# A change to a kernel

A Trainium2 kernel in raw Bass. Each change is traced through the code before it is run; then its result is given, and at the end why.

## The inputs

From the reference program:

~~~python
kernel_name = 'mk_lm_tower_d1_tok_ids768_r4_3e7bb3'
~~~

The reference program's inputs, by name, type and shape:

~~~text
x: int32 [64, 128]
fside_BSS_adj_cooc: float32 [64, 128, 128]
itok_BS_1_30519: int32 [64, 128]
fside_BSS_adj_het: float32 [64, 128, 128]
itok_BS_0_30521: int32 [64, 128]
fside_BSS_adj_isg: float32 [64, 128, 128]
itok_BS_1_30520: int32 [64, 128]
L0_tok_word_emb: float32 [30522, 192]
L0_tok_pos_emb: float32 [128, 192]
L0_tok_W_cooc: float32 [16, 192]
L0_tok_b_cooc: float32 [16]
L0_tok_W_het: float32 [16, 192]
L0_tok_b_het: float32 [16]
L0_tok_W_isg: float32 [16, 192]
L0_tok_b_isg: float32 [16]
L0_tok_W_proj: float32 [192, 240]
L0_tok_b_proj: float32 [192]
L0_tok_ln_gamma: float32 [192]
L0_tok_ln_beta: float32 [192]
L0_attn_w1: float32 [16, 3]
L0_attn_b1: float32 [16]
L0_attn_w2: float32 [16, 16]
L0_attn_b2: float32 [16]
L0_attn_w3: float32 [192, 16]
L0_attn_b3: float32 [192]
L0_attn_freq: float32 [16]
L0_attn_deltas_abs: float32 [192]
L0_attn_bias: float32 [192]
L0_ffn_Wr: float32 [8, 192]
L0_ffn_Wi: float32 [8, 768, 192]
L0_ffn_bi: float32 [8, 768]
L0_ffn_Wo: float32 [8, 192, 768]
L0_ffn_bo: float32 [8, 192]
~~~

## The kernel

This version passes the check below. Parts that the changes do not touch are left out, as marked.

~~~python
from contextlib import ExitStack
import concourse.bass as bass
from concourse import mybir
B, S, D = 64, 128, 192
V = 30522
GRAPHS, GD = 3, 16
E, F = 8, 768
D0 = 128
D1 = D - D0
PG = D1 + GRAPHS * GD
Q = 4
NQ = B // Q
FC = F // 128
WI, WO = 2 * F, FC * D
WE = WI + WO
UP, DOWN = WI + FC, WO + D
BLOB = UP + DOWN
XROW = 2 * D + 4
TS = 256
NT = (2 * B * S + E * (TS - 1)) // TS
NC = NT * TS // 128
CC = 8
NCH = D // CC
RING = 4
KG = GRAPHS * Q
QG = 4
GRP = QG * Q
NG = NQ // QG
XR = D // D1
HC = D // 2
PIECES = ((0, 8), (8, 24), (32, 32))
GROUPS = ((0, 32), (32, 32))
HALF = B // 2
RXN = 4
W3 = 3
WB = 2
ROUNDS = -(-NT // WB)
AHEAD = 3
RX = 4
TG = 16
TB = B // TG
PICKS = 2 * TB
ID_0 = float((127 + 7 - B) * S)
NFFT = 2 * S
EPS_TOK, EPS_LN = 1e-12, 1e-5
TWO_PI = 6.283185307179586
# ... lines 47 to 49 left out
MAGIC = 12582912.0
SPARE = TS
def tower(nc, t, out):
    fp32, bf16, i32, u32 = mybir.dt.float32, mybir.dt.bfloat16, mybir.dt.int32, mybir.dt.uint32
    ALU, ACT, AX = mybir.AluOpType, mybir.ActivationFunctionType, mybir.AxisListType
    ctx = ExitStack()
    with ctx:
        def sb(name, shape, dt=fp32):
            return ctx.enter_context(nc.sbuf_tensor(name, shape, dt))
        def sem(name):
            return ctx.enter_context(nc.semaphore(name))
        def repeat(ap, at, n):
            dims = [list(d) for d in ap.ap]
            dims.insert(at, [0, n])
            return bass.AP(tensor=ap.tensor, offset=ap.offset, ap=dims)
        def reverse(ap):
            dims = [list(d) for d in ap.ap]
            step, n = dims[-1]
            dims[-1] = [-step, n]
            return bass.AP(tensor=ap.tensor, offset=ap.offset + step * (n - 1), ap=dims)
        def after(eng, semaphore, value):
            if not isinstance(value, int) or value > 0:
                eng.wait_ge(semaphore, value)
        def steps(eng, n, body, first=1, last=0):
            for it in range(first):
                body(it)
            with eng.Fori(first, n - last) as it:
                body(it)
            for it in range(n - last, n):
                body(it)
        out_rows = out[0:B * S, :].rearrange("(b s) d -> b s d", s=S)
        kpad_d = nc.dram_tensor("kpad_d", (D, NFFT), fp32).ap()
        xtab_d = nc.dram_tensor("xtab_d", (B * S, XROW // 2), fp32).ap()
        blob_d = nc.dram_tensor("blob_d", (E, 128, BLOB), fp32).ap()
        def parts(room):
            up_w, down_w = room[:, 0:UP], room[:, UP:BLOB]
            return (up_w[:, 0:WI // 2].bitcast(bf16), up_w[:, WI // 2:WI].bitcast(bf16), up_w[:, WI:UP],
                    down_w[:, 0:WO // 2].bitcast(bf16), down_w[:, WO // 2:WO].bitcast(bf16), down_w[:, WO:DOWN])
        ident = sb("ident", [128, 128])
        identb = sb("identb", [128, 128], bf16)
        tri = sb("tri", [128, 128], bf16)
        ones_b = sb("ones_b", [128, 128], bf16)
        zero_f = sb("zero_f", [128, 2, D])
        iota_f = sb("iota_f", [128, 256])
        iota_r = sb("iota_r", [128, NC, 2], bf16)
# ... lines 95 to 97 left out
        cs = sb("cs", [128, 2, KG])
        ids_i = sb("ids_i", [128, 1 + GRAPHS, B], i32)
        wp0 = sb("wp0", [128, D])
        wp1 = sb("wp1", [PG, D])
# ... lines 102 to 109 left out
        filt = sb("filt", [128, 2, 4])
        net = sb("net", [16, 16 + D + 3 + 16 + S])
        w2T, w3T, net_cols = net[:, 0:16], net[:, 16:16 + D], net[:, 16 + D:19 + D]
        w1T, net_z = net[0:3, 19 + D:35 + D], net[0:3, 35 + D:35 + D + S]
        kT = sb("kT", [128, 2, NFFT])
        emb_g = sb("emb_g", [128, 2, Q, D])
        ev_g = sb("ev_g", [128, 2, GRAPHS, Q, D])
        adj_s = sb("adj_s", [128, 2, GRAPHS, Q, 128])
        gt_s = sb("gt_s", [128, 2, KG])
        xt0 = sb("xt0", [128, 2, Q * 128])
        xt1 = sb("xt1", [128, 2, Q * 128])
        ys = sb("ys", [128, 2, Q, D])
        stats = sb("stats", [128, GRP, 6])
        mv = sb("mv", [128, GRP, 2])
        rs = sb("rs", [128, 3, HALF])
        ln1 = sb("ln1", [128, Q])
        ln2 = sb("ln2", [128, 2, 2, Q])
        ln3 = sb("ln3", [128, 2, B])
        Hs = sb("Hs", [128, B, D])
        start = Hs[:, B - 8:B, :].rearrange("p b d -> p (b d)")
        share_w = Hs[:, B - 9, 0:128]
        pos, bproj = start[:, 0:D], start[:, D:2 * D]
        posT0, posT1 = start[:, 2 * D:2 * D + 128], start[0:D1, 2 * D + 128:2 * D + 256]
        dec = start[:, 2 * D + 256:2 * D + 512].rearrange("p (c t) -> p c t", c=2)
        sinb = start[0:16, 2 * D + 512:2 * D + 1152].rearrange("p (n t) -> p n t", n=5)
        U_room = sb("U", [128, max(D * B, B * XROW // 2)])
        U = U_room[:, 0:D * B]
        Ut = U.rearrange("p (c b) -> p c b", b=B)
        wst = sb("wst", [128, WE])
        blob = sb("blob", [128, BLOB])
        xrow_f = U_room[:, 0:B * XROW // 2].rearrange("p (b x) -> p b x", b=B)
# ... lines 141 to 154 left out
        def carve(n):
            at[0] += n
            assert at[0] <= 2 * GRAPHS * Q * D
            return rt[:, at[0] - n:at[0]]
        xn = carve(2 * Q * D).rearrange("p (a q d) -> p a q d", a=2, q=Q)
        def xn_of(i):
            return xn[:, i % RXN, :, :] if i % RXN < 2 else emb_g[:, i % RXN - 2, :, :]
        oh = carve(2 * E * B).rearrange("p (k b e) -> p k b e", k=2, e=E)
        sl = carve(E * B).rearrange("p (b e) -> p b e", e=E)
        ohb = sb("ohb", [128, E * B], bf16)
        cum = sb("cum", [128, E * B], bf16)
        def of_group(room, g):
            first, n = GROUPS[g]
            return room[:, E * first:E * (first + n)].rearrange("p (e b) -> p e b", e=E)
        cnt = carve(4 * E).rearrange("p (a e) -> p a e", a=4)
        slot = carve(2 * B)
        sloti = carve(3 * 2 * B).bitcast(i32).rearrange("p (a k b) -> p a k b", a=3, k=2)
        slq = sb("slq", [128, TG, 2, TB], bf16)
        slp = sb("slp", [128, TG, 2, TB], bf16)
        cnti = sb("cnti", [128, 2, E], i32)
        row_k = sb("row_k", [128, NC])
        row_o = carve(NC)
        id_f = carve(NC)
        id_g = sb("id_g", [128, NC], i32)
        id_s = sb("id_s", [128, NC], i32)
        eidr = carve(1)
        eid = sb("eid", [1, NT], i32)
        tp = old_adj[:, 0:2 * CC * 128].rearrange("p (a c t) -> p a c t", a=2, c=CC)
        seg = wst[:, 1600:1600 + E * HALF].rearrange("p (e b) -> p e b", e=E)
# ... lines 184 to 186 left out
        def sums(i):
            return bank[5 + i // 2][:, (i % 2) * NC:(i % 2 + 1) * NC]
# ... lines 189 to 191 left out
        def carve_h(n):
            at_h[0] += n
            assert at_h[0] <= D * B
            return flat[:, at_h[0] - n:at_h[0]]
# ... lines 196 to 203 left out
        bank = [ctx.enter_context(nc.psum_tensor(f"bank{i}", [128, 512], fp32)) for i in range(8)]
# ... lines 205 to 218 left out
        ev_in = [[sem(f"ev_in{p}{j}") for j in range(GRAPHS)] for p in range(2)]
        pool_turn = sem("pool_turn")
        sp_turn = sem("sp_turn")
        summed = sem("summed")
        colsum = sem("colsum")
        cs_ready = sem("cs_ready")
        emb_t = sem("emb_t")
        xt_ready = sem("xt_ready")
        gvec = sem("gvec")
        gt_ready = sem("gt_ready")
        gfeat = sem("gfeat")
        gfeat_ready = sem("gfeat_ready")
        proj = sem("proj")
        proj_read = sem("proj_read")
        ln_ready = sem("ln_ready")
        rows_done = sem("rows_done")
        moments_done = sem("moments_done")
        w_in = sem("w_in")
        w_hi = sem("w_hi")
        w_lo = sem("w_lo")
        w_out = sem("w_out")
        toep_in = [sem(f"toep_in{s}") for s in range(RING)]
        turned = sem("turned")
        conv = sem("conv")
        conv_read = sem("conv_read")
        rest_done = sem("rest_done")
        ln_done = sem("ln_done")
        hi_done = sem("hi_done")
        lo_done = sem("lo_done")
        xrow_out = sem("xrow_out")
        h_out = sem("h_out")
# ... lines 250 to 284 left out
        N_LOADS = 17
        def store_expert(eng, e):
            eng.wait_ge(w_lo, e + 1)
            eng.dma_start(blob_d[bass.ds(e, 1), :, :].rearrange("e p x -> p (e x)"), blob[:, :]).then_inc(w_out, 16)
        @block.sync
        def _(sp):
            n = [0]
            def load(dst, src):
                n[0] += 1
                sp.dma_start(dst, src).then_inc(loaded, 16)
# ... lines 295 to 316 left out
            def load_adj(i, p):
                for j in range(GRAPHS):
                    sp.dma_start(adj_s[:, p, j, :, :].rearrange("p r h -> p (r h)"),
                                 t["adj"][j][bass.ds(i * Q, Q), :, :].rearrange("b (c r) h -> (b c) (r h)", r=Q)).then_inc(adj_in[p], 16)
            def load_expert(e):
                sp.dma_start(wst[:, :], t["wsrc"][bass.ds(e, 1), :, :].rearrange("e p x -> p (e x)")).then_inc(w_in, 16)
                bi, bo = parts(blob)[2], parts(blob)[5]
                sp.dma_start(bi, t["bi"][bass.ds(e, 1), :, :].rearrange("e p x -> p (e x)")).then_inc(w_in, 16)
                sp.dma_start(bo,
                              t["bo"][bass.ds(e, 1), :, :].rearrange("e o x -> o (e x)").to_broadcast([128, D])).then_inc(w_in, 16)
            load_adj(0, 0)
            load_adj(1, 1)
            load_expert(0)
            with sp.Fori(0, NQ // 2 - 1) as it:
                for p in range(2):
                    sp.wait_ge(colsum, 2 * it + p + 1)
# ... lines 333 to 340 left out
            def load_toep(c, s):
                src = bass.AP(tensor=kpad_d.tensor, offset=c * (CC * NFFT), ap=[[1, 128], [NFFT, CC], [1, 128]])
                sp.dma_start(toep[:, s, :, :], src).then_inc(toep_in[s], 16)
            sp.wait_ge(gvec, NQ)
            for s in range(RING):
                load_toep(s, s)
# ... lines 347 to 351 left out
            def store_rows(g):
                sp.dma_start(out_rows[bass.ds(g * GRP, GRP), :, :].rearrange("b s d -> s b d"),
                             Hs[:, bass.ds(g * GRP, GRP), :]).then_inc(h_out, 16)
            def store_inputs(g):
                sp.wait_ge(wts_done, g // 2 + 1)
                sp.sem_inc(sp_turn, 1)
                sp.wait_ge(lo_done, QG * (g + 1))
                sp.sem_inc(sp_turn, 1)
                sp.dma_start(xtab_d[bass.ds(g * (GRP * S), GRP * S), :].rearrange("(b s) x -> s b x", s=S),
                             xrow_f[:, bass.ds(g * GRP, GRP), :]).then_inc(xrow_out, 16)
            sp.wait_ge(cast_done, 1)
            sp.dma_start(out[B * S:B * S + SPARE, :].rearrange("(a p) d -> p a d", a=2),
                         zero_f[:, :, :]).then_inc(h_out, 16)
            sp.wait_ge(conv_read, NCH)
            for g in range(NG):
# ... lines 367 to 372 left out
            def expert(q):
                return sp.value_load(eid[0:1, bass.ds(q, 1)], min_val=0, max_val=E - 1)
            def load_up(e, w):
                sp.dma_start(wbuf[w][:, 0:UP], blob_d[bass.ds(e, 1), :, 0:UP].rearrange("e p x -> p (e x)")).then_inc(wi_in[w], 16)
            def load_down(e, w):
                sp.dma_start(wbuf[w][:, UP:BLOB], blob_d[bass.ds(e, 1), :, UP:BLOB].rearrange("e p x -> p (e x)")).then_inc(wo_in[w], 16)
# ... lines 379 to 406 left out
        def _(pool):
            def gathers(i):
# ... lines 409 to 412 left out
                for b in range(Q):
                    pool.indirect_dma_start(emb_g[:, p, b, :], None, t["word_emb"],
                                            bass.IndirectOffsetOnAxis(ap=ids_i[:, 0, i * Q + b:i * Q + b + 1], axis=0)).then_inc(emb_in[p], 16)
                after(pool, gvec, i - 1)
                for j in range(GRAPHS):
                    landed = emb_in[p] if j < 2 else ev_in[p][0]
                    if j > 0:
                        pool.wait_ge(landed, 16 * Q * (i // 2 + 1))
                    for b in range(Q):
                        pool.indirect_dma_start(ev_g[:, p, j, b, :], None, t["word_emb"],
                                                bass.IndirectOffsetOnAxis(ap=ids_i[:, 1 + j, i * Q + b:i * Q + b + 1], axis=0)).then_inc(ev_in[p][j], 16)
            pool.wait_ge(ids_in, 16)
            for i in range(NQ):
                gathers(i)
            for c in range(D0 // CC, NCH):
# ... lines 428 to 430 left out
            def low(i):
                b = bass.ds(i * Q, Q)
                if i == 0:
                    pool.wait_ge(conv, NCH)
                turned_by = max(0, min(NQ, -(-((i + 1) * Q * XROW // 2 - 72 * B) // (Q * D1))))
                after(pool, xn_t, turned_by)
                rows, hi, lo = xn_of(i), xrow[:, b, 0:D], xrow[:, b, D:2 * D]
                pool.wait_ge(ln_done, i + 1)
                nc.gpsimd.tensor_copy(hi, rows).then_inc(hi_done, 1)
                pool.wait_ge(hi_done, i + 1)
                nc.gpsimd.tensor_tensor(lo[:, :, 0:D1], rows[:, :, D0:D], hi[:, :, D0:D], ALU.subtract)
                nc.gpsimd.tensor_tensor(lo[:, :, D1:D], rows[:, :, 0:D0], hi[:, :, 0:D0], ALU.subtract).then_inc(lo_done, 1)
            for i in range(NQ):
                low(i)
            def fetch(q):
                after(pool, hid, q - RX + 1)
                for h in range(2):
                    pool.indirect_dma_start(xg_f[:, q % RX, h, :], None, xtab_d,
                                            bass.IndirectOffsetOnAxis(ap=id_g[:, 2 * q + h:2 * q + h + 1], axis=0)).then_inc(xg_in[q % RX], 16)
            def add_rows(q):
                for h in range(2):
                    after(pool, scat[h], 16 * q)
                pool.wait_ge(yo_ready, q + 1)
                for h in range(2):
                    pool.indirect_dma_start(out, bass.IndirectOffsetOnAxis(ap=id_s[:, 2 * q + h:2 * q + h + 1], axis=0), yo[:, q % RX, h, :], None,
                                            compute_op=ALU.add).then_inc(scat[h], 16)
            pool.wait_ge(xrow_out, 16 * NG)
# ... lines 458 to 470 left out
        def _(pe):
            mm = nc.tensor.matmul
            pe.wait_ge(loaded, 16 * N_LOADS)
            mm(bank[7][0:16, 0:128], w1T, net_z, start=True, stop=True).then_inc(filt_step, 1)
            nc.tensor.transpose(bank[1][:, 0:128], pos[:, 0:D0], cst[:, 0:128])
            nc.tensor.transpose(bank[1][0:D1, 128:256], pos[:, D0:D], cst[:, 0:128]).then_inc(pos_t, 1)
            pe.wait_ge(pos_ts, 1)
            mm(bank[2][:, 0:D], posT0[:, :], wp0[:, :], start=True, stop=False)
            mm(bank[2][:, 0:D], posT1[:, :], wp1[0:D1, :], start=False, stop=True).then_inc(pos_t, 1)
            pe.wait_ge(cast_done, 1)
            for r in range(XR):
# ... lines 482 to 484 left out
            def filter_layer(n):
                pe.wait_ge(filt_in, n)
                if n == 1:
                    mm(bank[7][0:16, 128:256], w2T, sinb[:, 3, :], start=True, stop=True).then_inc(filt_step, 1)
                else:
                    mm(bank[7][:, 256:384], w3T[:, 0:D0], sinb[:, 4, :], start=True, stop=True)
                    mm(bank[7][0:D1, 384:512], w3T[:, D0:D], sinb[:, 4, :], start=True, stop=True).then_inc(filt_step, 1)
                    pe.wait_ge(kready, 2)
            def column_means(i, p):
                pe.wait_ge(summed, i + 1)
                after(pe, cs_ready, i)
                for j in range(GRAPHS):
                    k = p * KG + j * Q
                    last = mm(bank[0][:, k:k + Q], adj_s[:, p, j, 0, :], mean_w[:, :], start=True, stop=True)
                last.then_inc(colsum, 1)
            def turn_embeddings(it, i, p):
                after(pe, xt_ready, i)
                pe.wait_ge(emb_in[p], 16 * Q * (it + 1))
                for b in range(Q):
                    nc.tensor.transpose(bank[1][:, b * 128:(b + 1) * 128], emb_g[:, p, b, 0:D0], ident[:, :])
                    last = nc.tensor.transpose(bank[2][0:D1, b * 128:(b + 1) * 128], emb_g[:, p, b, D0:D], ident[:, :])
                last.then_inc(emb_t, 1)
            def graph_vectors(it, i, p):
                pe.wait_ge(cs_ready, i + 1)
                after(pe, gfeat_ready, i)
                for j in range(GRAPHS):
                    pe.wait_ge(ev_in[p][j], 16 * Q * (it + 1))
                    for b in range(Q):
                        k = j * Q + b
                        mm(bank[3][:, k:k + 1], ev_g[:, p, j, b, 0:D0], cs[:, p, k:k + 1], start=True, stop=True)
                        last = mm(bank[3][:, 16 + k:17 + k], ev_g[:, p, j, b, D - 128:D], cs[:, p, k:k + 1], start=True, stop=True)
                last.then_inc(gvec, 1)
            def graph_features(i):
                pe.wait_ge(gt_ready, i + 1)
                for j in range(GRAPHS):
                    for c in range(2):
                        last = mm(bank[3][:, 256:256 + Q], wg[:, c, j, :], gt_s[:, c, j * Q:(j + 1) * Q],
                                  start=j == 0 and c == 0, stop=j == GRAPHS - 1 and c == 1)
                last.then_inc(gfeat, 1)
            def project(i, p):
                after(pe, proj_read, i - 1)
                pe.wait_ge(gfeat_ready, i + 1)
                for b in range(Q):
                    ps = bank[4 + 2 * p + b // 2][:, (b % 2) * D:(b % 2 + 1) * D]
                    mm(ps, xt0[:, p, b * 128:(b + 1) * 128], wp0[:, :], start=True, stop=False)
                    last = mm(ps, xt1[0:PG, p, b * 128:(b + 1) * 128], wp1[:, :], start=False, stop=True)
                last.then_inc(proj, 1)
            def pair(it):
                for p in range(2):
                    i = 2 * it + p
                    opening = isinstance(it, int) and it == 0
                    turn_embeddings(it, i, p)
                    if not (isinstance(i, int) and i == NQ - 1):
                        column_means(i + 1, 1 - p)
                    graph_vectors(it, i, p)
                    graph_features(i)
                    if opening and p == 1:
                        filter_layer(2)
                    project(i, p)
                    if opening and p == 0:
                        filter_layer(1)
            column_means(0, 0)
            steps(pe, NQ // 2, pair, last=1)
            pe.wait_ge(rows_done, NQ)
            def chunk(it, s):
                c = it * RING + s
                pe.wait_ge(turned, c + 1)
                for k in range(CC):
                    n = 2 if k < CC - 1 else 1
                    last = mm(bank[6 + s % 2][:, k * B:(k + n) * B], tp[:, s % 2, k, :],
                              Ut[:, bass.ds(c * CC + k, n), :].rearrange("p c b -> p (c b)"), start=True, stop=True)
                last.then_inc(conv, 1)
            for s in range(RING):
                if s >= 2:
                    pe.wait_ge(conv_read, s - 1)
                chunk(0, s)
            with pe.Fori(1, NCH // RING) as it:
                for s in range(RING):
                    pe.wait_ge(conv_read, it * RING + s - 1)
                    chunk(it, s)
            def turn_quad(i):
                if i == 0:
                    pe.wait_ge(conv_read, NCH)
                after(pe, xnT_ready, i - 1)
                to = (bank[1], bank[2]) if i % 2 == 0 else (bank[5], bank[6])
                for h in range(Q // 2):
                    b = i * Q + 2 * h
                    if i == 0 and h == 0:
                        pe.wait_ge(rest_done, NCH - D0 // CC)
                    for c, part in enumerate((Hs[:, b, 0:D0], Hs[:, b + 1, 0:D0], rest_h[:, b:b + 2, :].rearrange("p b d -> p (b d)"))):
# ... lines 575 to 577 left out
            def score(i):
                p = i % 2
                g = next(k for k, (first, n) in enumerate(GROUPS) if i * Q < first + n)
                pe.wait_ge(xnT_ready, i + 1)
                after(pe, chosen, g - 1)
                for h in range(Q // 2):
                    at_h = (i * Q - GROUPS[g][0] + 2 * h) * E
                    for r in range(XR):
                        last = mm(bank[3 + g % 2][:, at_h:at_h + 128], xnT[:, p, XR * h + r, :], wr[:, r, :], start=r == 0, stop=r == XR - 1)
                last.then_inc(logits, 1)
            def rank(g):
                pe.wait_ge(hot_ready, g + 1)
                first, n = GROUPS[g]
                place = bank[7][:, E * first:E * (first + n)]
                by_row = lambda ap: ap.rearrange("p e b -> p b e")
                mm(place, tri[:, :], by_row(of_group(ohb, g)), start=True, stop=False)
                last = mm(place, ones_b[:, :], by_row(of_group(cum, g)), start=False, stop=g == 0)
                for k in range(g):
                    ends = of_group(cum, k)[:, :, GROUPS[k][1] - 1]
                    last = mm(place, ones_b[:, :], repeat(ends, 1, n), start=False, stop=k == g - 1)
                last = mm(bank[0][:, 0:E], ones_b[:, :], of_group(cum, g)[:, :, n - 1], start=g == 0, stop=g == len(GROUPS) - 1)
                last.then_inc(ranks, 1)
            pe.wait_ge(router_ready, 1)
            turn_quad(0)
            for i in range(NQ):
                if i + 1 < NQ:
                    turn_quad(i + 1)
                score(i)
            for g in range(len(GROUPS)):
                rank(g)
            pe.wait_ge(experts_at, 1)
            nc.tensor.transpose(bank[1][0:1, 0:128], eidr, ident[:, :]).then_inc(eid_turned, 1)
            zero_b = zero_f[:, 0, 0:64].bitcast(bf16)
            ramp = iota_r[:, :, :].rearrange("p n i -> p (n i)")[:, 0:2 * NC]
            for x in (5, 6):
                mm(bank[x][:, 0:2 * NC], zero_b, ramp, start=True, stop=False)
            for g in range(TG):
                pe.wait_ge(hot_p_ready, g + 1)
                pe.wait_ge(hot_s_ready, g + 1)
                for i in range(PICKS):
                    last = mm(sums(i % TB), hot_p[:, g % 2, i // 2, :, i % 2], hot_s[:, g % 2, i // 2, :, i % 2], start=False, stop=False)
                last.then_inc(pick_used, 1)
            for x in (5, 6):
                last = mm(bank[x][:, 0:2 * NC], zero_b, ramp, start=False, stop=True)
            last.then_inc(table, 1)
            pe.wait_ge(ids_done, 1)
            xT_ps = bank[0][:, :].bitcast(bf16)
            def turn_rows(q):
                pe.wait_ge(xg_in[q % RX], 32 * (q // RX + 1))
                for h in range(2):
                    for c in range(3):
                        last = nc.tensor.transpose(xT_ps[:, c * TS + h * 128:c * TS + h * 128 + 128],
                                                   xg[:, q % RX, h, c * 128:(c + 1) * 128], identb[:, :])
                last.then_inc(xg_t, 1)
            def up_tile(q):
# ... lines 633 to 637 left out
                for f in range(FC):
                    if f % 2 == 0:
                        after(pe, gelu, FC // 2 * (q - 1) + f // 2 + 1)
                    ps = bank[2 + f // 2][:, (f % 2) * TS:(f % 2 + 1) * TS]
                    a = slice(f * 128, (f + 1) * 128)
                    r = slice(F + f * 128, F + (f + 1) * 128)
                    mm(ps, hi[:, a], x0, start=True, stop=False)
                    mm(ps, hi[:, a], x2, start=False, stop=False)
                    mm(ps, lo[:, a], x0, start=False, stop=False)
                    mm(ps, hi[:, r], x1, start=False, stop=False)
                    last = mm(ps, lo[:, r], x1, start=False, stop=True)
                    if f % 2:
                        last.then_inc(up, 1)
            def down_tile(q):
# ... lines 652 to 654 left out
                pe.wait_ge(hid, q + 1)
                after(pe, biased, q - W3 + 1)
                for h in range(2):
                    ps = bank[5 + w][:, h * D:(h + 1) * D]
# ... lines 659 to 674 left out
        def _(act):
            f = nc.scalar.activation
            act.wait_ge(pos_t, 1)
            f(posT0[:, :], bank[1][:, 0:128], ACT.Copy)
            f(posT1[:, :], bank[1][0:D1, 128:256], ACT.Copy).then_inc(pos_ts, 1)
            def filter_sine(n):
                act.wait_ge(filt_arg, n + 1)
                f(sinb[:, 3 + n, :], sinb[:, 2, :], ACT.Sin).then_inc(filt_in, 1)
            def filter_decay():
                trow = cst[:, 512:640]
                f(dec[:, 0, :], trow, ACT.Exp, scale=filt[:, 0, 3:4])
                f(dec[0:D1, 1, :], trow[0:D1, :], ACT.Exp, scale=filt[0:D1, 1, 3:4]).then_inc(dec_done, 1)
            filter_sine(0)
            act.wait_ge(cast_done, 1)
            act.wait_ge(loaded, 16 * N_LOADS)
            def column_copy(i, p):
                act.wait_ge(colsum, i + 1)
                after(act, gvec, i - 1)
                f(cs[:, p, :], bank[0][:, p * KG:(p + 1) * KG], ACT.Copy).then_inc(cs_ready, 1)
            def embedding_copy(i, p):
                act.wait_ge(emb_t, i + 1)
                after(act, proj, i - 1)
                f(xt0[:, p, :], bank[1][:, :], ACT.Copy)
                f(xt1[0:D1, p, :], bank[2][0:D1, :], ACT.Copy).then_inc(xt_ready, 1)
            def graphs(i, p):
                act.wait_ge(gvec, i + 1)
                f(gt_s[:, 0, :], bank[3][:, 0:KG], ACT.Copy)
                f(gt_s[:, 1, :], bank[3][:, 16:16 + KG], ACT.Copy).then_inc(gt_ready, 1)
                act.wait_ge(gfeat, i + 1)
                f(xt1[D1:PG, p, :].rearrange("p (b s) -> p b s", b=Q), repeat(bank[3][D1:PG, 256:256 + Q], 2, 128), ACT.Relu,
                  bias=gbias[D1:PG, :]).then_inc(gfeat_ready, 1)
            def normal(i, p):
                act.wait_ge(ln_ready, i + 1)
                for b in range(Q):
                    last = f(Ut[:, :, bass.ds(i * Q + b, 1)].rearrange("p c b -> p (c b)"),
                             Hs[:, bass.ds(i * Q + b, 1), :].rearrange("p b d -> p (b d)"), ACT.Identity,
                             scale=ln2[:, p, 0, b:b + 1], bias=ln2[:, p, 1, b:b + 1])
                last.then_inc(rows_done, 1)
            def split_hi(e):
                act.wait_ge(w_in, 48 * (e + 1))
                f(parts(blob)[0], wst[:, 0:WI], ACT.Copy)
                f(parts(blob)[3], wst[:, WI:WE], ACT.Copy).then_inc(w_hi, 1)
            def pairs(it):
                for p in range(2):
                    i = 2 * it + p
                    embedding_copy(i, p)
                    if not (isinstance(i, int) and i == NQ - 1):
                        column_copy(i + 1, 1 - p)
                    graphs(i, p)
                    if isinstance(i, int) and i == 0:
                        filter_decay()
                        filter_sine(1)
                    if p:
                        split_hi(it)
                    if not (isinstance(i, int) and i == 0):
                        normal(i - 1, 1 - p)
                if not (isinstance(it, int) and it > 0):
                    store_expert(act, it)
            column_copy(0, 0)
            steps(act, NQ // 2, pairs, last=1)
            def turn(it, s):
                act.wait_ge(toep_in[s], 16 * (it + 1))
                after(act, conv, it * RING + s - 1)
                f(tp[:, s % 2, :, :], reverse(toep[:, s, :, :]), ACT.Copy).then_inc(turned, 1)
            turn(0, 0)
            turn(0, 1)
            normal(NQ - 1, 1)
            for s in range(2, RING):
                turn(0, s)
            with act.Fori(1, NCH // RING) as it:
                for s in range(RING):
                    turn(it, s)
            def seeds(k):
                first, n = PIECES[k]
                b = slice(first, first + n)
                act.wait_ge(var_ready, k + 1)
                f(seed[:, 1, b], seed[:, 0, b], ACT.Sqrt, scale=-2.0).then_inc(seed_ready, 1)
            def row_part(b):
                i = b // Q
                if b % Q == 0:
                    act.wait_ge(moments_done, next(k for k, (first, n) in enumerate(PIECES) if b < first + n) + 1)
                    after(act, lo_done, i - RXN + 1)
                last = f(xn_of(i)[:, b % Q, :], Hs[:, b, :], ACT.Identity, scale=ln3[:, 0, b:b + 1], bias=ln3[:, 1, b:b + 1])
                if b % Q == Q - 1:
                    last.then_inc(ln_done, 1)
            def turned_parts(i):
                p = i % 2
                src = (bank[1], bank[2]) if p == 0 else (bank[5], bank[6])
                act.wait_ge(xn_t, i + 1)
                after(act, logits, i - 1)
                f(xnT[:, p, 0:4, :], src[0][:, :].rearrange("p (c n) -> p c n", c=4), ACT.Copy)
                f(xnT[:, p, 4:6, :], src[1][:, 0:256].rearrange("p (c n) -> p c n", c=2), ACT.Copy).then_inc(xnT_ready, 1)
            def gap_exp(h):
                act.wait_ge(gap_ready, h + 1)
                b = slice(h * HALF, (h + 1) * HALF)
                f(wsm[:, 1, b], wsm[:, 0, b], ACT.Exp).then_inc(exp_done, 1)
            f(junk[:, :], mean_w[:, 0:1], ACT.Sqrt)
            done = 0
            for i in range(NQ):
                turned_parts(i)
                if i in (0, 5, 12):
                    seeds((0, 5, 12).index(i))
                if i == NQ - 1:
                    gap_exp(0)
                while done < min(3 * (i - 1), 8 + 3 * max(0, i - 6)):
# ... lines 780 to 786 left out
            for g in range(TG):
                act.wait_ge(hot_q_ready, g + 1)
                after(act, pick_used, g - 1)
                for k in range(2):
                    m = slice(k * TB // 2, (k + 1) * TB // 2)
                    last = f(hot_s[:, g % 2, m, :, :], hot_q[:, g % 2, m, :, :], ACT.Copy, scale=powers[:, k, g:g + 1])
                last.then_inc(hot_s_ready, 1)
            act.wait_ge(h_out, 16 * (NG + 1))
            def hidden(q, w):
                bi = parts(wbuf[q % WB])[2]
                for c in range(0, FC, 2):
                    act.wait_ge(up, FC // 2 * q + c // 2 + 1)
                    for d in (c, c + 1):
                        ps = bank[2 + c // 2][:, (d % 2) * TS:(d % 2 + 1) * TS]
                        f(hh[w][:, d, :], ps, ACT.Gelu, bias=bi[:, d:d + 1])
                        last = f(hf[w][:, d, :], ps, ACT.Gelu, bias=bi[:, d:d + 1])
                    last.then_inc(gelu, 1)
            for q in range(NT):
                after(act, down, q - W3 + 1)
                hidden(q, q % W3)
        @block.vector
        def _(dve):
# ... lines 809 to 811 left out
            v.tensor_copy(ident[:, :], cst[:, 0:128])
            v.tensor_copy(identb[:, :], cst[:, 0:128])
            v.tensor_scalar(tri[:, :], cst[:, 128:256], -1.0, None, ALU.add)
            v.tensor_copy(iota_f[:, :], cst[:, 256:512])
            v.tensor_copy(iota_r[:, :, :], repeat(cst[:, 256:256 + NC], 2, 2))
            v.memset(ones_b[:, :], 1.0)
            v.memset(zero_f[:, :, :], 0.0)
            v.memset(mean_w[:, :], 0.0)
            for h in range(2):
# ... lines 821 to 824 left out
            v.memset(onesf[:, :], 1.0)
            v.tensor_scalar(rev_e[:, :], cst[:, 256:256 + E], -1.0, float(E), ALU.mult, ALU.add)
            fence()
            for b in range(Q):
# ... lines 829 to 831 left out
            for j in range(GRAPHS):
                for c, first in ((0, 0), (1, 128 - D1)):
                    v.memset(wg[first:128, c, j, 0:D1 + j * GD], 0.0)
                    v.memset(wg[first:128, c, j, D1 + (j + 1) * GD:128], 0.0)
            v.tensor_scalar(filt[:, 0, 3:4], filt[:, 0, 0:1], -1.0, None, ALU.mult)
            v.tensor_scalar(filt[0:D1, 1, 3:4], filt[0:D1, 1, 0:1], -1.0, None, ALU.mult).then_inc(cast_done, 1)
            def filter_argument(n):
                dve.wait_ge(filt_step, n + 1)
                fence()
                v.tensor_scalar(sinb[:, 0, :], bank[7][0:16, n * 128:(n + 1) * 128], net_cols[:, n:n + 1], net_cols[:, 2:3], ALU.add, ALU.mult)
                fence()
                v.tensor_scalar(sinb[:, 1, :], sinb[:, 0, :], 1.0 / TWO_PI, MAGIC, ALU.mult, ALU.add)
                fence()
                v.tensor_scalar(sinb[:, 1, :], sinb[:, 1, :], MAGIC, None, ALU.subtract)
                src = sinb[:, 0, :]
                if n:
                    dve.wait_ge(filt_in, n)
                for c in (C1, C2, C3):
                    fence()
                    v.scalar_tensor_tensor(sinb[:, 2, :], sinb[:, 1, :], -c, src, ALU.mult, ALU.add)
                    src = sinb[:, 2, :]
                fence()
                v.tensor_scalar(sinb[:, 2, :], sinb[:, 2, :], 3.1415925, -3.1415925, ALU.min, ALU.max).then_inc(filt_arg, 1)
            def filter_taps():
                dve.wait_ge(filt_step, 3)
                dve.wait_ge(dec_done, 1)
                for c, n in ((0, D0), (1, D1)):
                    kk = kT[0:n, c, 0:S]
                    v.tensor_scalar(kk, bank[7][0:n, 256 + 128 * c:384 + 128 * c], filt[0:n, c, 1:2], 1.0 / NFFT, ALU.add, ALU.mult)
                    fence()
                    v.tensor_tensor(kk, kk, dec[0:n, c, :], ALU.mult)
                    fence()
                    v.tensor_tensor(kT[0:n, c, S - 1:S], kT[0:n, c, S - 1:S], filt[0:n, c, 2:3], ALU.add).then_inc(kready, 1)
            dve.wait_ge(pos_t, 2)
            v.tensor_tensor(posb[:, :], bank[2][:, 0:D], bproj[:, :], ALU.add).then_inc(pos_done, 1)
            dve.wait_ge(router_mean, 1)
            for h in range(2):
                e = slice(h * E, (h + 1) * E)
                half = slice(h * D1, (h + 1) * D1)
                v.tensor_tensor(wr[:, h, e], wr[:, h, e], bank[5][:, e], ALU.subtract)
                last = v.tensor_tensor(wr[half, 2, e], wr[half, 2, e], bank[5][half, e], ALU.subtract)
            last.then_inc(router_ready, 1)
            def rsqrt(n, out_ap, eps):
                y, t, x = rs[:, 0, 0:n], rs[:, 1, 0:n], rs[:, 2, 0:n]
                v.tensor_scalar(x, mv[:, 0:n, 1], eps, None, ALU.add)
                fence()
                v.tensor_scalar(y.bitcast(i32), x.bitcast(i32), 1, None, ALU.logical_shift_right)
                v.tensor_scalar(x, x, -0.5, None, ALU.mult)
                fence()
                v.tensor_scalar(y.bitcast(i32), y.bitcast(i32), -1.0, float(0x5F3759DF), ALU.mult, ALU.add)
                for step in range(3):
                    fence()
                    v.tensor_tensor(t, y, y, ALU.mult)
                    fence()
                    v.tensor_tensor(t, t, x, ALU.mult)
                    fence()
                    v.scalar_tensor_tensor(out_ap if step == 2 else y, t, 1.5, y, ALU.add, ALU.mult)
                fence()
            def aggregate(n):
                fence()
                for b in range(n):
                    v.bn_aggr(mv[:, b, :], stats[:, b, :])
                fence()
            def moments(n, src):
                for b in range(n):
                    v.bn_stats(stats[:, b, :], src(b))
                aggregate(n)
            def rows(i, p):
                dve.wait_ge(proj, i + 1)
                for h in range(Q // 2):
                    last = v.tensor_tensor(ys[:, p, 2 * h:2 * h + 2, :], bank[4 + 2 * p + h][:, 0:2 * D].rearrange("p (b d) -> p b d", b=2),
                                           repeat(posb[:, :], 1, 2), ALU.add)
                last.then_inc(proj_read, 1)
                fence()
                moments(Q, lambda b: ys[:, p, b, :])
                rsqrt(Q, ln1[:, :], EPS_TOK)
                h = lambda b: Hs[:, bass.ds(i * Q + b, 1), :].rearrange("p b d -> p (b d)")
                for b in range(Q):
                    v.scalar_tensor_tensor(ys[:, p, b, :], ys[:, p, b, :], mv[:, b, 0:1], gamma[:, :], ALU.subtract, ALU.mult)
                fence()
                for b in range(Q):
                    v.scalar_tensor_tensor(h(b), ys[:, p, b, :], ln1[:, b:b + 1], beta[:, :], ALU.mult, ALU.add)
                fence()
                moments(Q, h)
                after(dve, rows_done, i - 1)
                rsqrt(Q, ln2[:, p, 0, :], EPS_LN)
                v.scalar_tensor_tensor(ln2[:, p, 1, :], mv[:, 0:Q, 0], -1.0, ln2[:, p, 0, :], ALU.mult, ALU.mult).then_inc(ln_ready, 1)
                fence()
            def split_lo(e):
                dve.wait_ge(w_hi, e + 1)
                hi_up, lo_up, _, hi_down, lo_down, _ = parts(blob)
                v.tensor_tensor(lo_up, wst[:, 0:WI], hi_up, ALU.subtract)
                v.tensor_tensor(lo_down, wst[:, WI:WE], hi_down, ALU.subtract).then_inc(w_lo, 1)
            def row_sums(i, p, turn):
                dve.wait_ge(adj_in[p], 16 * GRAPHS * turn)
                a = adj_s[:, p, :, :, :]
                v.tensor_tensor(a[:, :, 0:2, :], a[:, :, 0:2, :], a[:, :, 2:4, :], ALU.add)
                fence()
                v.tensor_tensor(a[:, :, 0, :], a[:, :, 0, :], a[:, :, 1, :], ALU.add).then_inc(summed, 1)
            row_sums(0, 0, 1)
            row_sums(1, 1, 1)
            filter_argument(0)
            def pairs(it):
                if not (isinstance(it, int) and it == NQ // 2 - 1):
                    row_sums(2 * it + 2, 0, it + 2)
                rows(2 * it, 0)
                if isinstance(it, int) and it == 0:
                    filter_argument(1)
                    filter_taps()
                if not (isinstance(it, int) and it > 0):
                    split_lo(it)
                if not (isinstance(it, int) and it == NQ // 2 - 1):
                    row_sums(2 * it + 3, 1, it + 2)
                rows(2 * it + 1, 1)
            steps(dve, NQ // 2, pairs, last=1)
            split_lo(E - 1)
            fence()
            v.memset(seg[:, :, :], 1.0)
            fence()
            v.memset(seg[:, :, 0:1], 0.0)
            def add_conv(it, s):
                c = it * RING + s
                dve.wait_ge(conv, c + 1)
                h = Hs[:, :, bass.ds(c * CC, CC)]
                v.tensor_tensor(h, h, bank[6 + s % 2][:, :].rearrange("p (c b) -> p b c", b=B), ALU.add).then_inc(conv_read, 1)
            fence()
            def block_stats(r, places):
                for b in places:
                    v.bn_stats(hstats[:, b, r, :], Hs[:, b:b + 1, r * D1:(r + 1) * D1].rearrange("p b d -> p (b d)"))
# ... lines 961 to 973 left out
            def variances(k):
                first, n = PIECES[k]
                block_stats(2, range(first, first + n))
                fence()
                for b in range(first, first + n):
                    v.bn_aggr(hmv[:, b, :], hstats[:, b, :, :])
                fence()
                b = slice(first, first + n)
                v.tensor_scalar(seed[:, 0, b], hmv[:, b, 1], EPS_LN, -0.5, ALU.add, ALU.mult).then_inc(var_ready, 1)
            def scales(k):
                first, n = PIECES[k]
                b = slice(first, first + n)
                dve.wait_ge(seed_ready, k + 1)
                t = rs[:, 0, 0:n]
                v.reciprocal(seed[:, 2, b], seed[:, 1, b])
                fence()
                v.tensor_tensor(t, seed[:, 2, b], seed[:, 2, b], ALU.mult)
# ... lines 991 to 1019 left out
            def hot_sum(g):
                first, n = GROUPS[g]
                b = slice(first, first + n)
                flat_e = lambda ap: ap.rearrange("p e b -> p (e b)")
                v.tensor_tensor(of_group(ohb, g).rearrange("p e b -> p b e"), oh[:, 0, b, :], oh[:, 1, b, :], ALU.add)
                fence()
                v.tensor_tensor_scan(flat_e(of_group(cum, g)), flat_e(seg), flat_e(of_group(ohb, g)), 0.0,
                                     ALU.mult, ALU.add).then_inc(hot_ready, 1)
            def gaps(h):
                b = slice(h * HALF, (h + 1) * HALF)
                v.tensor_tensor(wsm[:, 0, b], wsm[:, 0, b], ln3[:, 0, b], ALU.mult).then_inc(gap_ready, 1)
            def shares(h):
                b = slice(h * HALF, (h + 1) * HALF)
                dve.wait_ge(exp_done, h + 1)
                v.tensor_scalar(wsm[:, 2, b], wsm[:, 1, b], 1.0, None, ALU.add)
                fence()
                v.reciprocal(wsm[:, 3, b], wsm[:, 2, b])
                fence()
                v.tensor_copy(xrow_f[:, b, D], wsm[:, 3, b])
                v.scalar_tensor_tensor(xrow_f[:, b, D + 1], wsm[:, 1, b], 1.0, wsm[:, 3, b], ALU.subtract, ALU.mult).then_inc(wts_done, 1)
# ... lines 1040 to 1080 left out
            def one_hot(out, places, g, width):
                here = places[:, g, :, :].rearrange("p k (m i) -> p (k m) i", i=2)
                return v.tensor_tensor(out, repeat(iota_r[:, 0:width, :], 1, PICKS // 2), repeat(here, 2, width), ALU.is_equal)
            for g in range(TG):
# ... lines 1085 to 1088 left out
                if g == 1:
                    dve.wait_ge(eid_turned, 1)
                    v.tensor_scalar(eid[:, :], bank[1][0:1, 0:NT], float(E - 1), None, ALU.min).then_inc(eid_done, 1)
            dve.wait_ge(table, 1)
            v.tensor_scalar(id_f, sums(0), 2.0 ** -B, None, ALU.mult)
# ... lines 1094 to 1113 left out
            def transposed(q, w):
                dve.wait_ge(xg_t, q + 1)
                v.tensor_copy(xgT[:, w, :, :], bank[0][:, :].bitcast(bf16)[:, 0:3 * TS].rearrange("p (c n) -> p c n", c=3)).then_inc(xgT_ready, 1)
            def weights(q, w):
                for h in range(2):
                    v.scalar_tensor_tensor(wk[:, w, h:h + 1], xg_f[:, q % RX, h, D + 1:D + 2], row_k[:, 2 * q + h:2 * q + h + 1],
                                           xg_f[:, q % RX, h, D:D + 1], ALU.mult, ALU.add)
            def split_hidden(q, w, blocks):
                for c in blocks:
                    dve.wait_ge(gelu, FC // 2 * q + c // 2 + 1)
                    last = v.tensor_tensor(hl[w][:, c:c + 2, :], hf[w][:, c:c + 2, :], hh[w][:, c:c + 2, :], ALU.subtract)
                return last
            def bias_out(q):
                w, x = q % W3, q % RX
                for h in range(2):
                    after(dve, scat[h], 16 * (q - RX + 1))
                dve.wait_ge(down, q + 1)
                v.tensor_tensor(yo[:, x, :, :], bank[5 + w][:, 0:2 * D].rearrange("p (h d) -> p h d", h=2),
                                repeat(parts(wbuf[q % WB])[5], 1, 2), ALU.add).then_inc(biased, 1)
                fence()
                for h in range(2):
                    last = v.tensor_scalar(yo[:, x, h, :], yo[:, x, h, :], wk[:, w, h:h + 1], None, ALU.mult)
                last.then_inc(yo_ready, 1)
# ... lines 1137 to 1148 left out
def kernel(**inputs):
# ... lines 1150 to 1153 left out
    L = "L0_tok_"
# ... lines 1155 to 1158 left out
    cst = np.concatenate([np.eye(128, dtype=np.float32), (r[:, None] < r[None, :]).astype(np.float32),
                          np.tile(np.arange(256, dtype=np.float32), (128, 1)), np.tile(t[::-1], (128, 1)), r[:, None],
# ... lines 1161 to 1187 left out
    for name, x in arrays.items():
        feeds[f"in_{name}"] = np.ascontiguousarray(x)
        handles[name] = nc.dram_tensor(f"in_{name}", x.shape, mybir.dt.from_np(x.dtype), kind="ExternalInput").ap()
    handles["adj"] = [handles[f"adj{j}"] for j in range(GRAPHS)]
    out = nc.dram_tensor("out_0", (B * S + SPARE, D), mybir.dt.float32, kind="ExternalOutput").ap()
# ... lines 1193 to 1196 left out
~~~

## The check

Each version is built for the chip and then run in the instruction-level simulator with its race detector on. The run must end, and the outputs must be finite and agree with the reference within bounds. A version can fail by a data race, a semaphore race, a deadlock, NaN or inf, wrong values, a read of memory that it has not written, or a refusal by the build. The simulator fills memory that was never written with NaN and refuses most reads of bytes that still belong to an earlier tile. The race detector takes semaphore waits and drains, with what follows from them, as order. Queue order serves between TensorE's matmuls and transposes, except in the row-tile case below; on another engine it does not order a compute instruction's write after an earlier compute instruction's read, whatever the distance. It also counts as data races, when nothing orders them, two engines on one PSUM bank and 32-partition quadrant, reads included; two matmuls from different row tiles of one tiling mode into one bank and quadrant; and two Pool instructions in which different Q7 cores both read or both write the same 16 partitions, the cores being counted from each operand's start partition. A wait on an engine's compute instruction covers its earlier compute instructions. Most reads of SBUF or PSUM bytes last written under another tensor's name are refused, padding included.

## Change 1, to the kernel above

~~~diff
--- before.py
+++ after.py
@@ -122,6 +122,7 @@
         stats = sb("stats", [128, GRP, 6])
         mv = sb("mv", [128, GRP, 2])
         rs = sb("rs", [128, 3, HALF])
+        spread = sb("spread", [128, 2, Q])
         ln1 = sb("ln1", [128, Q])
         ln2 = sb("ln2", [128, 2, 2, Q])
         ln3 = sb("ln3", [128, 2, B])
@@ -231,6 +232,8 @@
         proj = sem("proj")
         proj_read = sem("proj_read")
         ln_ready = sem("ln_ready")
+        spread_in = sem("spread_in")
+        spread_out = sem("spread_out")
         rows_done = sem("rows_done")
         moments_done = sem("moments_done")
         w_in = sem("w_in")
@@ -529,22 +532,34 @@
                     mm(ps, xt0[:, p, b * 128:(b + 1) * 128], wp0[:, :], start=True, stop=False)
                     last = mm(ps, xt1[0:PG, p, b * 128:(b + 1) * 128], wp1[:, :], start=False, stop=True)
                 last.then_inc(proj, 1)
+            zero_b = zero_f[:, 0, 0:64].bitcast(bf16)
+            def idle_passes(n, i, p):
+                after(pe, proj_read, i - 1)
+                for _ in range(n):
+                    mm(bank[4 + 2 * p][:, 0:128], zero_b, identb[:, :], start=True, stop=True)
             def pair(it):
                 for p in range(2):
                     i = 2 * it + p
                     opening = isinstance(it, int) and it == 0
+                    closing = isinstance(it, int) and it == NQ // 2 - 1
                     turn_embeddings(it, i, p)
+                    graph_vectors(it, i, p)
                     if not (isinstance(i, int) and i == NQ - 1):
                         column_means(i + 1, 1 - p)
-                    graph_vectors(it, i, p)
+                    if closing:
+                        idle_passes(12, i, p)
                     graph_features(i)
                     if opening and p == 1:
                         filter_layer(2)
+                    if closing:
+                        idle_passes(12, i, p)
                     project(i, p)
                     if opening and p == 0:
                         filter_layer(1)
             column_means(0, 0)
             steps(pe, NQ // 2, pair, last=1)
+            pe.wait_ge(spread_in, 2 * NQ - 1)
+            idle_passes(80, NQ, 0)
             pe.wait_ge(rows_done, NQ)
             def chunk(it, s):
                 c = it * RING + s
@@ -607,7 +622,6 @@
                 rank(g)
             pe.wait_ge(experts_at, 1)
             nc.tensor.transpose(bank[1][0:1, 0:128], eidr, ident[:, :]).then_inc(eid_turned, 1)
-            zero_b = zero_f[:, 0, 0:64].bitcast(bf16)
             ramp = iota_r[:, :, :].rearrange("p n i -> p (n i)")[:, 0:2 * NC]
             for x in (5, 6):
                 mm(bank[x][:, 0:2 * NC], zero_b, ramp, start=True, stop=False)
@@ -696,13 +710,18 @@
                 after(act, proj, i - 1)
                 f(xt0[:, p, :], bank[1][:, :], ACT.Copy)
                 f(xt1[0:D1, p, :], bank[2][0:D1, :], ACT.Copy).then_inc(xt_ready, 1)
-            def graphs(i, p):
+            def vector_copy(i):
                 act.wait_ge(gvec, i + 1)
                 f(gt_s[:, 0, :], bank[3][:, 0:KG], ACT.Copy)
                 f(gt_s[:, 1, :], bank[3][:, 16:16 + KG], ACT.Copy).then_inc(gt_ready, 1)
+            def features(i, p):
                 act.wait_ge(gfeat, i + 1)
                 f(xt1[D1:PG, p, :].rearrange("p (b s) -> p b s", b=Q), repeat(bank[3][D1:PG, 256:256 + Q], 2, 128), ACT.Relu,
                   bias=gbias[D1:PG, :]).then_inc(gfeat_ready, 1)
+            def roots(i):
+                for k in range(2):
+                    act.wait_ge(spread_in, 2 * i + k + 1)
+                    f(spread[:, 1, :], spread[:, 0, :], ACT.Sqrt).then_inc(spread_out, 1)
             def normal(i, p):
                 act.wait_ge(ln_ready, i + 1)
                 for b in range(Q):
@@ -718,9 +737,12 @@
                 for p in range(2):
                     i = 2 * it + p
                     embedding_copy(i, p)
+                    if not (isinstance(i, int) and i == 0):
+                        roots(i - 1)
+                    vector_copy(i)
                     if not (isinstance(i, int) and i == NQ - 1):
                         column_copy(i + 1, 1 - p)
-                    graphs(i, p)
+                    features(i, p)
                     if isinstance(i, int) and i == 0:
                         filter_decay()
                         filter_sine(1)
@@ -738,6 +760,7 @@
                 f(tp[:, s % 2, :, :], reverse(toep[:, s, :, :]), ACT.Copy).then_inc(turned, 1)
             turn(0, 0)
             turn(0, 1)
+            roots(NQ - 1)
             normal(NQ - 1, 1)
             for s in range(2, RING):
                 turn(0, s)
@@ -871,21 +894,18 @@
                 v.tensor_tensor(wr[:, h, e], wr[:, h, e], bank[5][:, e], ALU.subtract)
                 last = v.tensor_tensor(wr[half, 2, e], wr[half, 2, e], bank[5][half, e], ALU.subtract)
             last.then_inc(router_ready, 1)
-            def rsqrt(n, out_ap, eps):
-                y, t, x = rs[:, 0, 0:n], rs[:, 1, 0:n], rs[:, 2, 0:n]
-                v.tensor_scalar(x, mv[:, 0:n, 1], eps, None, ALU.add)
-                fence()
-                v.tensor_scalar(y.bitcast(i32), x.bitcast(i32), 1, None, ALU.logical_shift_right)
-                v.tensor_scalar(x, x, -0.5, None, ALU.mult)
-                fence()
-                v.tensor_scalar(y.bitcast(i32), y.bitcast(i32), -1.0, float(0x5F3759DF), ALU.mult, ALU.add)
-                for step in range(3):
-                    fence()
-                    v.tensor_tensor(t, y, y, ALU.mult)
-                    fence()
-                    v.tensor_tensor(t, t, x, ALU.mult)
-                    fence()
-                    v.scalar_tensor_tensor(out_ap if step == 2 else y, t, 1.5, y, ALU.add, ALU.mult)
+            def rsqrt(out_ap, eps, turn):
+                y, t, x = rs[:, 0, 0:Q], rs[:, 1, 0:Q], rs[:, 2, 0:Q]
+                v.tensor_scalar(spread[:, 0, :], mv[:, 0:Q, 1], eps, None, ALU.add).then_inc(spread_in, 1)
+                v.tensor_scalar(x, mv[:, 0:Q, 1], eps, -0.5, ALU.add, ALU.mult)
+                dve.wait_ge(spread_out, turn)
+                v.reciprocal(y, spread[:, 1, :])
+                fence()
+                v.tensor_tensor(t, y, y, ALU.mult)
+                fence()
+                v.tensor_tensor(t, t, x, ALU.mult)
+                fence()
+                v.scalar_tensor_tensor(out_ap, t, 1.5, y, ALU.add, ALU.mult)
                 fence()
             def aggregate(n):
                 fence()
@@ -904,7 +924,7 @@
                 last.then_inc(proj_read, 1)
                 fence()
                 moments(Q, lambda b: ys[:, p, b, :])
-                rsqrt(Q, ln1[:, :], EPS_TOK)
+                rsqrt(ln1[:, :], EPS_TOK, 2 * i + 1)
                 h = lambda b: Hs[:, bass.ds(i * Q + b, 1), :].rearrange("p b d -> p (b d)")
                 for b in range(Q):
                     v.scalar_tensor_tensor(ys[:, p, b, :], ys[:, p, b, :], mv[:, b, 0:1], gamma[:, :], ALU.subtract, ALU.mult)
@@ -914,7 +934,7 @@
                 fence()
                 moments(Q, h)
                 after(dve, rows_done, i - 1)
-                rsqrt(Q, ln2[:, p, 0, :], EPS_LN)
+                rsqrt(ln2[:, p, 0, :], EPS_LN, 2 * i + 2)
                 v.scalar_tensor_tensor(ln2[:, p, 1, :], mv[:, 0:Q, 0], -1.0, ln2[:, p, 0, :], ALU.mult, ALU.mult).then_inc(ln_ready, 1)
                 fence()
             def split_lo(e):
@@ -934,9 +954,10 @@
             def pairs(it):
                 if not (isinstance(it, int) and it == NQ // 2 - 1):
                     row_sums(2 * it + 2, 0, it + 2)
+                if isinstance(it, int) and it == 0:
+                    filter_argument(1)
                 rows(2 * it, 0)
                 if isinstance(it, int) and it == 0:
-                    filter_argument(1)
                     filter_taps()
                 if not (isinstance(it, int) and it > 0):
                     split_lo(it)
~~~

### Trace

1. Hunks in order.
 - SBUF `spread` [128, 2, 4] fp32 is added, 32 bytes per partition.
 - Semaphores `spread_in` and `spread_out` are added.
 - PE: `zero_b` is defined earlier; `idle_passes` writes `bank[4 + 2 * p][:, 0:128]`; `graph_vectors(i)` now precedes `column_means(i+1)`; idle passes run in the closing pair, and 80 more follow a wait on `spread_in` >= 31.
 - PE: the later definition of `zero_b` goes.
 - ACT: `graphs` is split into `vector_copy` and `features`, and `roots` is added.
 - ACT: `roots(i-1)` and `vector_copy(i)` come before `column_copy(i+1)`.
 - ACT: `roots(NQ - 1)` follows `turn(0, 1)`.
 - DVE: `rsqrt` takes ACT's square root and one Newton step; its two callers pass a turn.
 - DVE: `filter_argument(1)` moves before `rows(0)`.

2. Does the new `rsqrt` compute the right value? `spread[:, 0]` is var+eps, ACT writes its Sqrt, and y = 1/sqrt. x = (var+eps)*-0.5. t = y*y, then t*x, then (t+1.5)*y, which is y(1.5 - 0.5·a·y²). The Trainium skill gives Sqrt tens of ULP of error on [1,2), and one Newton step squares a relative error that small. The values agree with the former three-step form.

3. Handshake counts. `rows(i)` increments `spread_in` to 2i+1 and 2i+2, and waits `spread_out` for 2i+1 and 2i+2. `roots(i)` waits `spread_in` for 2i+1 and 2i+2, giving one increment each. i=0: 1, 2. i=7: 15, 16. i=15: 31, 32. ACT calls `roots(i-1)` for i=1..15 and then `roots(15)`, so 32 increments meet 32 waits. Each semaphore has one producing engine, so no other increment can satisfy a wait.

4. Can `spread` be overwritten while it is read? DVE's next write of `spread[:, 0]` follows `dve.wait_ge(spread_out, turn)`, which comes from the ACT instruction that read it. ACT's next write of `spread[:, 1]` follows `spread_in` from a DVE instruction later than `v.reciprocal(y, spread[:, 1, :])`, with fences between, and a wait covers earlier instructions. Its first read follows ACT's first write. Ordered both ways.

5. DVE neighbours inside `rsqrt`. `mv` is written in `aggregate`, which ends in `fence()`. `x` goes to `rs[:, 2]` before the fences ahead of `t*x`. `y` from the reciprocal is fenced before use. The closing `fence()` covers the next trip. `ln2[:, p, 0, :]` is still protected by `after(dve, rows_done, i - 1)`, which precedes the call. `mv` is also read after the fences by `ys - mean`, and the next `aggregate` begins with a fence.

6. Opening: does ACT's `filter_sine(1)` lock against `roots(0)`? `filter_sine(1)` sits in ACT trip 0 and needs `filt_arg` 2; `roots(0)` is in trip 1. `rows(0)` now blocks until `roots(0)`, so `filter_argument(1)` after `rows(0)` would close a circle. It now runs first. It needs `filt_step` 2, from `filter_layer(1)` after `project(0)`; `project(0)` needs only `gfeat_ready` 1 and no `proj_read`, and `filter_layer(1)` needs `filt_in` 1. ACT's `features(0)` precedes `filter_sine(1)`. `filter_taps` needs `filt_step` 3: `filter_layer(2)` follows `graph_features(1)`, which needs `vector_copy(1)` after `roots(0)`, and that needs only `rows(0)`. PE's `kready` wait then meets `filter_taps`. No circle.

7. Middle trip, i=6 and i=7 (it=3). ACT trip 7: `embedding_copy(7)`, `roots(6)`, `vector_copy(7)`, `column_copy(8)`, `features(7)`, `split_hi(3)`, `normal(6)`. `roots(6)` needs both passes of `rows(6)`; the second needs `rows_done` 5, that is `normal(4)`, done in trip 5. `rows(6)` needs `proj` 7, issued in PE trip 6, and `row_sums(8)` before it needs an adjacency load gated by `colsum` 7, from `column_means(6)` in PE trip 5.
 `split_lo(3)` follows `rows(6)` and waits for `split_hi(3)`, whose predecessors need only `row_sums(8)`, already past. `store_expert(act, 3)` needs that `split_lo(3)`. Trip 8's `roots(7)` needs `rows(7)`, behind `row_sums(9)`, gated by `colsum` 8 from `column_means(7)`. All edges run backward in time.

8. The reordered PE and ACT pair. `graph_vectors(i)` needs `cs_ready` i+1, from `column_copy(i)` in ACT trip i-1, and `gfeat_ready` i. `column_means(i+1)` needs `summed` i+2 and `cs_ready` i+1. ACT's `vector_copy(i)` wants `gvec` i+1, issued before `column_means`, then `column_copy(i+1)` wants `colsum` i+2. Orders match.
 Bank 3: PE writes it after `gfeat_ready`; ACT reads it after `gvec`; `graph_features` writes it after `gt_ready`; ACT reads it after `gfeat`. Bank 0 alternates through `colsum` and `cs_ready`. `gt_s` is rewritten only after `features(i-1)` waited for `gfeat`.

9. Idle passes against DVE reads of PSUM. At i=14, `proj_read` >= 13 means `rows(12)` has finished with banks 4 and 5; bank 4 is written. At i=15, `proj_read` >= 14 covers `rows(13)` on banks 6 and 7; bank 6 is written. The tail call uses p=0 and `proj_read` >= 15, so `rows(14)` has left bank 4, while `rows(15)` reads 6 and 7. At i=14 and i=15 `project` opens each of its groups with `start=True` afterwards, so cleared bits and zeros do no harm.
 Both operands are bf16 [128, 128]: 64 fp32 zeros as 128 bf16, and `identb`. Both were written before `cast_done`, which PE has awaited. The later ramp passes still find `zero_b` in the same function scope.

10. Tail. PE waits for 31, the first pass of `rows(15)`, which needs `proj` 16, already issued. The second pass needs `normal(13)`, from ACT trip 14. ACT reaches `roots(15)` after `turn(0, 0)` and `turn(0, 1)`, which need `toep_in[0]` and `toep_in[1]`; their conv waits are dropped, the values being -1 and 0. SP loads these after `sp.wait_ge(gvec, NQ)`.
 Could SP stand before that on something after `rows(15)`? `split_lo(E - 1)` now depends on `roots(15)`, hence on the two turns. If SP stored expert 7 ahead of the first toep loads, a circle would result. Lines 333 to 340 and 347 to 351 are left out, so the store's place is not printed. The printed loads show no such wait. This remains the one unsettled point.

11. `tp` lies in the old adjacency room and is written in `turn(0, 0)`. `column_means(15)` is in PE trip 14, before `graph_vectors(15)`, so `gvec` 16 covers that last read despite the swap.

12. Legality: Sqrt from SBUF to SBUF on ACT, `reciprocal` on DVE, and register expressions such as 2*i+1 resemble operands used beside them. The 32 bytes are small; the space total cannot be formed. No printed line calls the old `rsqrt(n, ...)` form any more.

13. Weighing: no printed line gives a fault. The riskiest new access is the circle among DVE, ACT and PE through `spread_out`, closed at the opening by `filter_argument(1)` standing before `rows(0)` and at the tail by the turns needing, by the printed lines, nothing later than `gvec` 16. The unseen SP lines leave a small chance of deadlock. The version is expected to pass.

Verdict before the run: it passes the check (chance of passing: 84 in 100).

### Result

The version passed the check. It also gave the right result on a Trainium2 chip.

## Why change 1 passed

A near version failed with a data race:

~~~text
PsumBankConflict: PSUM bank conflict (core 0): PE WRITE(bank7) and the earlier DVE READ(bank7) both use PSUM bank 7, partitions 0-31, and nothing orders them: the earlier instruction is DVE instruction #616 and engine PE is only synchronized with DVE instructions through #614.
Prior Instruction I-11608 : DVE TensorTensor out=[dt.float32@ys_set+1152:[[1536, 128], [1, 384]]] in=[dt.float32@bank7_set:[[512, 128], [1, 384]], dt.float32@posb_set:[[192, 128], [0, 2], [1, 192]]] op=AluOpType.add  update:S[proj_read]++1
[cut]
~~~

From that version to this one:

~~~diff
--- before.py
+++ after.py
@@ -534,8 +534,8 @@
                 last.then_inc(proj, 1)
             zero_b = zero_f[:, 0, 0:64].bitcast(bf16)
-            def idle_passes(n):
+            def idle_passes(n, i, p):
+                after(pe, proj_read, i - 1)
                 for _ in range(n):
-                    mm(bank[7][:, 0:128], zero_b, ident_rows, start=True, stop=True)
-            ident_rows = identb[:, :]
+                    mm(bank[4 + 2 * p][:, 0:128], zero_b, identb[:, :], start=True, stop=True)
             def pair(it):
                 for p in range(2):
@@ -548,10 +548,10 @@
                         column_means(i + 1, 1 - p)
                     if closing:
-                        idle_passes(12)
+                        idle_passes(12, i, p)
                     graph_features(i)
                     if opening and p == 1:
                         filter_layer(2)
                     if closing:
-                        idle_passes(12)
+                        idle_passes(12, i, p)
                     project(i, p)
                     if opening and p == 0:
@@ -560,5 +560,5 @@
             steps(pe, NQ // 2, pair, last=1)
             pe.wait_ge(spread_in, 2 * NQ - 1)
-            idle_passes(80)
+            idle_passes(80, NQ, 0)
             pe.wait_ge(rows_done, NQ)
             def chunk(it, s):
~~~

The place most easily broken is the added matmuls, which write PSUM that DVE may still read in `rows`. `after(pe, proj_read, i - 1)` with `bank[4 + 2 * p]` keeps it right. At i=14 PE waits for 13, so `rows(12)` has left bank 4; at i=15 it waits for 14, so `rows(13)` has left bank 6. The tail takes bank 4 after 15.

The near version wrote `bank[7][:, 0:128]` with no such wait. The message's DVE read is the h=1 add of an odd `rows` (`ys_set+1152`, bank 7, `proj_read`). Likely it is `rows(13)` against the first twelve passes at i=14: PE's latest DVE knowledge there is `summed` from `row_sums(15)`, which DVE issues just before that trip's two adds, matching #614 against #616. `project(14)`'s own wait comes later, and asks only for 13.

The deciding rule, from the message and the Trainium skill's PSUM page, is that two engines on one bank and quadrant need an order.

The new handshake holds too: 32 `spread_in` and 32 `spread_out` increments meet their waits, and `filter_argument(1)` precedes `rows(0)`, so `filter_sine(1)` in ACT trip 0 does not wait behind `roots(0)`.

The trace in hindsight. Step 9 decided it: it took the bank and the `proj_read` count for i=14, i=15 and the tail, the check that the near version's passes fail, likely at i=14. Step 7 is false in "whose predecessors need only `row_sums(8)`": `roots(6)` also needs both passes of `rows(6)`. These too precede `split_lo(3)` on DVE, so its conclusion stands. Step 10 rested on SP's left-out lines; the pass settles its doubt about a circle through expert 7's store. Step 11 assumed where `tp` lies, since the definition of `old_adj` is not printed.

To carry over. When filler matmuls are added to a PSUM bank that another engine drains, check for each call that a wait before it covers the last read of that very bank, including where a later wait of the next real user comes too late.
